# A change to a kernel

A Trainium2 kernel in raw Bass. Each change is traced through the code before it is run; then its result is given, and at the end why.

## The inputs

The reference program's inputs, by name, type and shape:

~~~text
L0_attn_x: float32 [2, 1024, 256]
L0_attn_Wq: float32 [256, 256]
L0_attn_Wk: float32 [256, 256]
L0_attn_Wv: float32 [256, 256]
L0_attn_Wo: float32 [256, 256]
L0_ffn_w_gate_up: float32 [2048, 256]
L0_ffn_w_down: float32 [256, 1024]
L1_attn_Wq: float32 [2048, 256]
L1_attn_Wk: float32 [512, 256]
L1_attn_Wv: float32 [512, 256]
L1_attn_Wo: float32 [256, 2048]
L1_attn_Wkc: float32 [32, 128]
L1_attn_Wgslc: float32 [16, 256]
L1_attn_Wgswa: float32 [16, 256]
L1_ffn_w_gate: float32 [1024, 256]
L1_ffn_w_up: float32 [1024, 256]
L1_ffn_w_down: float32 [256, 1024]
L2_attn_W_in: float32 [256, 4640]
L2_attn_b_in: float32 [4640]
L2_attn_conv_w: float32 [2560, 4]
L2_attn_conv_b: float32 [2560]
L2_attn_A_log: float32 [32]
L2_attn_D_param: float32 [32]
L2_attn_dt_bias: float32 [32]
L2_attn_norm_w: float32 [2048]
L2_attn_W_out: float32 [2048, 256]
L2_attn_b_out: float32 [256]
L2_attn_mup_vector: float32 [4640]
L2_ffn_w1: float32 [704, 256]
L2_ffn_w2: float32 [704, 256]
L2_ffn_w3: float32 [256, 704]
L3_attn_Ws: float32 [256, 32]
L3_attn_Wa: float32 [256, 32]
L3_attn_Wo: float32 [256, 256]
L3_attn_bo: float32 [256]
L3_ffn_router_w: float32 [256, 16]
L3_ffn_W1: float32 [16, 256, 512]
L3_ffn_W2: float32 [16, 512, 256]
~~~

## The kernel

This version passes the check below. Parts that the changes do not touch are left out, as marked.

~~~python
import numpy as np
from contextlib import ExitStack
import concourse.bass as bass
from concourse import mybir
F32 = mybir.dt.float32
U32 = mybir.dt.uint32
I32 = mybir.dt.int32
F32R = mybir.dt.float32r
ALU = mybir.AluOpType
ACT = mybir.ActivationFunctionType
AX = mybir.AxisListType
T = 2048
NT = 16
D = 256
NEG = -1.0e30
X0, XNT0, CONST0, WA0, WF0, WK0, EX0, END = 0, 4096, 8192, 9216, 22224, 28672, 52000, 53200
EW0 = END - 14 * 2048
R0 = END - 24832
SLOTS = (2 * T + 16 * 127) // 128
class Signal:
    def __init__(self, sem, base):
        self.sem, self.base = sem, base
class Waits:
    def __init__(self, engine):
        self.engine, self.had = engine, {}
    def wait_ge(self, signal, n):
        n = n + signal.base if n > 0 else 0
        if n > self.had.get(signal.sem.name, 0):
            self.had[signal.sem.name] = n
            self.engine.wait_ge(signal.sem, n)
class Slots:
    def __init__(self, n):
        self.n, self.at, self.freed = n, -1, [None] * n
    def take(self, name, count):
        self.at = (self.at + 1) % self.n
        before, self.freed[self.at] = self.freed[self.at], (name, count)
        return self.at, before
class Order:
    def __init__(self):
        self.steps, self.count, self.no = [], {}, {}
    def add(self, *step):
        n = self.count.get(step[0], 0)
        self.count[step[0]] = n + 1
        self.no[step] = n
        self.steps.append(step)
class Tally:
    def __init__(self):
        self.n, self.at = 0, {}
    def add(self, *key):
        self.n += 1
        self.at[key] = self.n
class Net:
    def __init__(self, nc, ctx, ins, outs):
        self.nc, self.ctx, self.ins, self.outs = nc, ctx, ins, outs
        with nc.sbuf_tensor("whole", [128, END], F32) as self.whole:
            pass
        self.front = ctx.enter_context(nc.sbuf_tensor("front", [128, R0], F32))
        with nc.sbuf_tensor("back", [128, END - R0], F32) as self.back:
            pass
        self.rounded = ctx.enter_context(nc.sbuf_tensor("rounded", [128, END - R0], F32R))
        self.PS = ctx.enter_context(nc.psum_tensor("ps", [128, 8, 512], F32))
# ... lines 62 to 66 left out
        self.ident = self.sb(CONST0, 128)
        self.mask = self.sb(CONST0 + 128, 128)
        self.ones = self.sb(CONST0 + 256, 128)
        self.eps = self.sb(CONST0 + 384, 1)
        self.misc = CONST0 + 400
    def flag(self, name, total):
        if name not in self.sems:
            self.sems[name] = self.ctx.enter_context(self.nc.semaphore(name))
            self.made[name] = 0
        base = self.made[name]
        self.made[name] += total
        return Signal(self.sems[name], base)
    def view(self, tensor, at, shape):
        n = int(np.prod(shape))
        assert 0 <= at and at + n <= tensor.shape[1]
        v = tensor[:, at:at + n]
        if len(shape) == 2:
            v = v.rearrange("p (a b) -> p a b", a=shape[0])
        elif len(shape) == 3:
            v = v.rearrange("p (a b c) -> p a b c", a=shape[0], b=shape[1])
        return v
    def sbr(self, at, *shape):
        return self.view(self.rounded, at - R0, shape)
    def sbw(self, at, *shape):
        return self.view(self.whole, at, shape)
    def sb(self, at, *shape):
        if at >= R0:
            return self.view(self.back, at - R0, shape)
        return self.view(self.front, at, shape)
# ... lines 96 to 100 left out
    def dve(self, e, w):
        pass
    def pool(self, e, w):
        pass
    def sp(self, e, w):
        pass
class Barrier(Stage):
    def __init__(self, net):
        self.all = net.flag("all_done", 4)
# ... lines 110 to 115 left out
    def dve(self, e, w):
        e.drain().then_inc(self.all.sem, 1)
        w.wait_ge(self.all, 4)
    def pool(self, e, w):
        e.drain().then_inc(self.all.sem, 1)
        w.wait_ge(self.all, 4)
    def sp(self, e, w):
        w.wait_ge(self.all, 4)
class Begin(Stage):
    def __init__(self, net):
        self.net = net
        self.x = net.flag("x_in", 16)
        self.blank = net.flag("blank", 2)
        self.const = net.flag("consts", 2)
# ... lines 130 to 133 left out
    def dve(self, e, w):
        w.wait_ge(self.const, 2)
        w.wait_ge(self.x, 16)
    def pool(self, e, w):
        k = self.net
        e.memset(k.ones, 1.0)
        e.memset(k.eps, 1e-5)
        e.memset(k.ident, 0.0).then_inc(self.blank.sem, 1)
        e.memset(k.mask, 0.0).then_inc(self.blank.sem, 1)
        w.wait_ge(self.blank, 2)
        e.affine_select(out=k.ident, in_=k.ident, compare_op=ALU.not_equal, fill=1.0, base=0, pattern=[[-1, 128]],
                        channel_multiplier=1).then_inc(self.const.sem, 1)
        e.affine_select(out=k.mask, in_=k.mask, compare_op=ALU.is_ge, fill=NEG, base=0, pattern=[[-1, 128]],
                        channel_multiplier=1).then_inc(self.const.sem, 1)
        w.wait_ge(self.const, 2)
# ... lines 149 to 157 stand in the diff
            e.dma_start(dst, self.net.ins[src]).then_inc(self.arrived.sem, 16)
class Norm(Stage):
    def __init__(self, net, XN=None, work=WK0):
        self.net, self.XN = net, XN
# ... lines 162 to 208 left out
class Ffn(Stage):
    def __init__(self, net, Wgu, Wd, load, work=WK0):
        self.net, self.Wgu, self.Wd, self.load = net, Wgu, Wd, load
        self.tmp = [net.sb(work + 512 * i, 512) for i in range(3)]
        self.H = [net.sb(work + 1536 + 4096 * i, 8, 512) for i in range(2)]
        self.order = Order()
        for tt in range(5):
# ... lines 216 to 227 left out
    def pe(self, e, w):
        PS, XNT = self.net.PS, self.net.XNT
        w.wait_ge(self.load.arrived, self.load.total)
        for step in self.order.steps:
# ... lines 232 to 261 left out
        X, PS = self.net.X, self.net.PS
        for step in self.order.steps:
# ... lines 264 to 277 left out
class Heads(Stage):
    def __init__(self, net, gates):
        self.net, self.gates = net, gates
        self.units = [(b, g, qt) for b in range(2) for g in range(4) for qt in range(8)]
        order = self.order = Order()
        order.add("v", 0)
        ready, rest, end = [], [], None
        for n, (b, g, qt) in enumerate(self.units):
# ... lines 286 to 313 left out
        bank = Slots(3)
        self.bank = {}
# ... lines 316 to 340 left out
        self.mk = s("a_masked", 256)
        self.mx = s("a_max", 256)
        self.ex = s("a_exp", 256)
        self.rc = s("a_recip", 256)
        self.rg = s("a_recip_gate", 256 if gates else 0)
        self.np = s("a_norm_pool", 192)
# ... lines 347 to 355 left out
        sb = net.sb
        self.Q = sb(WK0, 4, 1024)
        self.Kt = sb(WK0 + 4096, 1024)
        self.aT = sb(WK0 + 9216, 4, 1024)
        work = WK0 + (13568 if gates else 13312)
        self.P = [sb(work + 4096 * i, 4, 1024) for i in range(2)]
        self.PT = [sb(work + 8192 + 512 * i, 512) for i in range(3)]
# ... lines 363 to 371 left out
    def take(self, w, key):
        i, before = self.bank[key]
        if before:
            w.wait_ge(self.freed[before[0]], before[1])
        return self.net.PS[:, 4 + i, :]
# ... lines 377 to 380 left out
        qt = self.units[n][2]
# ... lines 382 to 387 left out
    def pe_turn(self, e, w, step):
        _, n, j = step
# ... lines 390 to 426 left out
    def dve_end(self, e, w, n, h):
# ... lines 428 to 436 left out
        if h == 3:
            w.wait_ge(self.rg if self.gates else self.rc, i + 1)
# ... lines 439 to 441 left out
    def pool_end(self, e, w, n, h):
        if h < 3:
            st, nk = self.st[n % 2], 128 * (self.units[n][2] + 1)
            w.wait_ge(self.rg if self.gates else self.rc, 4 * n + h + 1)
            r = 3 if self.gates else 2
            e.tensor_scalar(self.P[n % 2][:, h, :nk], self.P[n % 2][:, h, :nk], st[:, r, h:h + 1], 1.0, ALU.mult,
                            ALU.mult).then_inc(self.np.sem, 1)
    def dve_out(self, e, w, step):
        _, group, i = step
        m = self.order.no[step]
        x = self.net.X[:, (group // 4) * 8 + i:(group // 4) * 8 + i + 2, :]
# ... lines 453 to 490 stand in the diff
            at = [((i + 0.5) / len(l) * r, n, i) for n, (l, r) in enumerate(lists) for i in range(len(l))]
            for _, n, i in sorted(at):
                order.add(*lists[n][0][i])
        def proj(k):
            return [("proj", k, x, tt) for x in range(2) for tt in range(2)]
        def first(u):
            q = units[u][3]
            return [("s1", u, t, r, h) for t in range(4) for r in range(q + 1) for h in range(4)] + [("max", u), ("mt", u)]
        def second(u):
            out = []
# ... lines 501 to 508 stand in the diff
        order.add("kq", 1)
        for i in range(8):
            order.add("v", 0, i)
        merge((first(0), 1))
        for u in range(16):
            k = u // 4
            if u == 8:
                for i in range(8):
                    order.add("v", 1, i)
# ... lines 518 to 541 stand in the diff
                for i in range(2):
                    self.slot[step + (i,)] = ring.take("d", step + (i,))
                    p.add(*step, i)
                    d.add(*step, i)
# ... lines 546 to 558 stand in the diff
                    d.add("less", step[1])
                d.add("high", step[1])
                d.add(*step)
# ... lines 562 to 607 stand in the diff
                _, k, x, tt = step
                tok = slice(k // 2 * 1024 + tt * 512, k // 2 * 1024 + tt * 512 + 512)
                c = slice(k % 2 * 128, k % 2 * 128 + 128)
                for i in range(2):
# ... lines 612 to 614 left out
                    t.then_inc(P.sem, 1)
            elif kind == "v":
                _, b, i = step
# ... lines 618 to 621 left out
                t.then_inc(P.sem, 1)
            elif kind == "s1":
                _, u, t4, r, h = step
                q = self.units[u][3]
# ... lines 626 to 637 stand in the diff
                t.then_inc(P.sem, 1)
            elif kind == "mt":
                u = step[1]
# ... lines 641 to 697 stand in the diff
        w.wait_ge(self.load.arrived, self.load.total)
        for i in range(2):
            e.activation(self.W[0][i], self.W[0][i], ACT.Copy, scale=0.25).then_inc(self.scaled.sem, 1)
        for step in self.order.steps:
            kind = step[0]
            if kind == "proj":
# ... lines 704 to 727 stand in the diff
                elif u > 0:
                    w.wait_ge(self.products, self.pn["pv", u - 1, self.blocks(u - 1) - 2 + j])
                e.activation(self.PT[j % 2][:, 2 * a:2 * a + 2, c:512], PS[:, 2 * a:2 * a + 2, c:512],
# ... lines 731 to 740 stand in the diff
        for step in self.order.steps:
            kind = step[0]
            if kind == "proj":
                _, k, x, tt = step
                o = slice(tt * 512, tt * 512 + 512)
                w.wait_ge(self.products, self.pn[step + (0,)])
                if x or k:
                    before = (k, 0, tt) if x else (k - 1, 1, tt)
                    w.wait_ge(self.pooled, self.gn[("proj", *before)])
                e.tensor_tensor(self.ra[tt], self.bank(step + (0,)), self.Tc[:, o], ALU.mult).then_inc(D.sem, 1)
                w.wait_ge(self.products, self.pn[step + (1,)])
                if (k, x, tt) != (0, 0, 0):
                    before = (k, x, 0) if tt else (k, 0, 1) if x else (k - 1, 1, 1)
                    w.wait_ge(self.pooled, self.gn[("turn", *before)])
                e.tensor_tensor(self.rb, self.bank(step + (1,)), self.Ts[:, o], ALU.mult).then_inc(D.sem, 1)
            elif kind == "s1":
                _, u, t, r, h = step
                n = min(512, 128 * (4 * self.units[u][3] + t + 1) - 512 * r)
                w.wait_ge(self.products, self.pn[step])
                if u > 1:
                    w.wait_ge(D, self.dn["max", u - 2])
                e.tensor_reduce(self.nm[u % 2][:, r, t, h:h + 1], self.bank(step)[:, 0:n], AX.X, ALU.max,
                                negate=True).then_inc(D.sem, 1)
            elif kind == "max":
                u = step[1]
                nm = self.nm[u % 2]
                q = self.units[u][3]
                w.wait_ge(D, self.dn["s1", u, 3, q, 3])
# ... lines 769 to 809 stand in the diff
                _, k, x, tt = step
                o = slice(tt * 512, tt * 512 + 512)
                w.wait_ge(self.results, self.dn[step + (1,)])
# ... lines 813 to 829 stand in the diff
                z = step[1]
                k, s = z // 2, z % 2
# ... lines 832 to 847 stand in the diff
        self.Wq = sb(WA0, 2, 2048)
        self.Wk, self.Wv = sb(WA0 + 4096, 2, 512), sb(WA0 + 5120, 2, 512)
        self.Wo = sb(WA0 + 6144, 16, 256)
        self.Tc, self.Ts = sb(WA0 + 10240, 1024), sb(WA0 + 11264, 1024)
        self.Wg = sb(WA0 + 12288, 2, 32)
        self.tmp = [sb(EX0 + 512 * i, 512) for i in range(2)]
        self.V = sb(WK0 + 5120, 8, 512)
        self.G = sb(WK0 + 13312, 16, 16)
        self.sg = sb(WK0 + 13568, 16, 32)
        self.scale = float(np.float32(1.0) / np.sqrt(np.float32(128.0)))
        self.load = Load(net, "w_attn", [(self.Wq, "l1_wq"), (self.Wk, "l1_wk"), (self.Wv, "l1_wv"),
                                         (self.Wo, "l1_wo"), (self.Tc, "l1_tc"), (self.Ts, "l1_ts"),
                                         (self.Wg, "l1_wg")])
    def plan(self, net):
        Heads.__init__(self, net, True)
    def pe(self, e, w):
        net, PS, XNT = self.net, self.net.PS, self.net.XNT
# ... lines 865 to 871 left out
        for step in self.order.steps:
# ... lines 873 to 881 left out
            elif kind == "proj":
                G = step[1]
# ... lines 884 to 895 left out
            elif kind == "score":
                _, n, h = step
# ... lines 898 to 902 left out
            elif kind == "mul":
                _, n, j = step
# ... lines 905 to 911 left out
            elif kind == "out":
                _, G, i = step
# ... lines 914 to 921 left out
        PS = self.net.PS
# ... lines 923 to 927 left out
        for step in self.order.steps:
# ... lines 929 to 948 left out
        PS = self.net.PS
        w.wait_ge(self.sig, 16)
        e.tensor_tensor(self.G, self.sg[:, :, 0:16], self.sg[:, :, 16:32], ALU.add).then_inc(self.gate.sem, 1)
        for step in self.order.steps:
# ... lines 953 to 976 left out
        for step in self.order.steps:
# ... lines 978 to 992 left out
    def __init__(self, net):
        self.net = net
        self.zero = net.sb(CONST0 + 784, 128)
        self.blank = net.flag("clear_blank", 1)
        self.done = net.flag("clear_done", 16)
    def pool(self, e, w):
        e.memset(self.zero, 0.0).then_inc(self.blank.sem, 1)
# ... lines 1000 to 1005 left out
        self.net = net
        sb, m = net.sb, net.misc
# ... lines 1008 to 1012 left out
        self.sel = [net.sbr(R0 + 128 * i, 128) for i in range(2)]
# ... lines 1014 to 1029 left out
        self.pair = net.sbr(EX0 + 1056, 64)
# ... lines 1031 to 1039 left out
        self.load = Load(net, "w_attn", [(self.Win, "l2_win"), (self.Wout, "l2_wout"), (self.vec, "l2_vec"),
                                         (self.dv, "l2_dt"), (self.bout, "l2_bout")])
class MambaBias(Stage):
    def __init__(self, net, mem):
        self.net, self.mem = net, mem
        self.read = net.flag("b_read", 1)
    def dve(self, e, w):
        m = self.mem
        w.wait_ge(m.load.arrived, m.load.total)
        e.tensor_tensor(m.bm, m.bin, m.mup, ALU.mult)
        e.drain().then_inc(self.read.sem, 1)
    def pool(self, e, w):
        net, m = self.net, self.mem
        for i in range(4):
            e.tensor_copy(m.ident4[:, i * 128:i * 128 + 128], net.ident)
        w.wait_ge(m.load.arrived, m.load.total)
        w.wait_ge(self.read, 1)
        for i in range(NT):
            e.tensor_tensor(net.X[:, i, :], net.X[:, i, :], m.bout, ALU.add)
class MambaSteps(Stage):
    def __init__(self, net, mem):
        self.net, self.m = net, mem
# ... lines 1062 to 1071 left out
        self.high = s("d_high", 4)
    def pe(self, e, w):
        net, m = self.net, self.m
# ... lines 1075 to 1088 left out
        net, m = self.net, self.m
# ... lines 1090 to 1095 left out
        rows = net.sb(WK0 + 12304, 2048)
# ... lines 1097 to 1101 left out
        net, m = self.net, self.m
# ... lines 1103 to 1157 left out
    def pool(self, e, w):
        m, ident = self.m, self.net.ident
        e.memset(m.mhalf, -0.5)
        e.tensor_tensor(m.pair, ident[:, 0:64], ident[:, 64:128], ALU.add)
        e.memset(m.RAW[:, :, 0:3], 0.0)
class MambaScan(Stage):
    def __init__(self, net, mem):
        self.net, self.m = net, mem
        order = self.order = Order()
# ... lines 1167 to 1204 left out
        self.pn, self.an, self.dn, self.gn = p.at, a.at, d.at, g.at
        ring_a, ring_b = Slots(2), Slots(3)
        self.slot = {}
        for step in order.steps:
# ... lines 1209 to 1256 left out
        self.products = net.flag("m_products", p.n)
        self.activations = net.flag("m_activations", a.n)
        self.results = net.flag("m_dve_results", d.n)
        self.pooled = net.flag("m_pool_results", g.n)
        self.crep = [net.flag("m_crep%d" % i, 64 * 16) for i in range(2)]
        self.w12 = net.flag("w_ffn", 16)
    A, B, S, Y = (0, 1), (2, 3, 4), 7, (5, 6)
# ... lines 1264 to 1269 left out
    def take(self, w, key, banks):
        i, before = self.slot[key]
        if before:
            engine, freed = before
            if engine == "a":
                w.wait_ge(self.activations, self.an[freed])
            else:
                w.wait_ge(self.results, self.dn[freed])
        return self.net.PS[:, banks[i], :]
    def bank(self, key, banks):
        return self.net.PS[:, banks[self.slot[key][0]], :]
    def pe(self, e, w):
        net, m, P = self.net, self.m, self.products
        ident, XNT = net.ident, net.XNT
        S = net.PS[:, self.S, 0:256].rearrange("p (c d) -> p c d", c=4)
        for step in self.order.steps:
# ... lines 1286 to 1390 left out
        net, m, A = self.net, self.m, self.activations
        for step in self.order.steps:
# ... lines 1393 to 1433 left out
    def dve(self, e, w):
        net, m, D = self.net, self.m, self.results
        S = net.PS[:, self.S, 0:256].rearrange("p (c d) -> p c d", c=4)
        for step in self.order.steps:
# ... lines 1438 to 1532 left out
        net, m, G = self.net, self.m, self.pooled
        for step in self.order.steps:
# ... lines 1535 to 1573 left out
        for step in self.order.steps:
# ... lines 1575 to 1590 left out
        self.net, self.m, self.scan = net, mem, scan
# ... lines 1592 to 1596 left out
        self.high = net.flag("q_high", 8)
        self.sum = net.flag("q_sum", 3)
# ... lines 1599 to 1601 left out
        self.low = net.flag("q_low", 3)
# ... lines 1603 to 1614 left out
        net, m, st = self.net, self.m, self.st
# ... lines 1616 to 1632 left out
    def pool(self, e, w):
        for i in range(8):
            tt, k = i // 2, i % 2
            tok = slice(tt * 512, tt * 512 + 512)
            w.wait_ge(self.high, i + 1)
            e.tensor_tensor(self.XL[:, k, tok], self.net.XNT[:, k, tok], self.XH[:, k, tok], ALU.subtract)
# ... lines 1639 to 1641 left out
    def __init__(self, net, q, work=WA0):
        self.net, self.q = net, q
# ... lines 1644 to 1646 left out
        self.order = Order()
        for tt in range(5):
# ... lines 1649 to 1659 left out
    def rows(f):
        return 64 if f == 5 else 128
    def pe(self, e, w):
        PS, q = self.net.PS, self.q
        XP = (q.XH, q.XL)
        for step in self.order.steps:
# ... lines 1666 to 1703 left out
        X, PS = self.net.X, self.net.PS
        for step in self.order.steps:
# ... lines 1706 to 1719 left out
    def pool(self, e, w):
        for n in range(24):
            tt, f = n // 6, n % 6
            r = self.rows(f)
            w.wait_ge(self.hi, n + 1)
            w.wait_ge(self.d, 2 * (tt - 1))
            e.tensor_tensor(self.H[tt % 2][:r, 1, f, :], self.prod[n % 3][:r, :], self.H[tt % 2][:r, 0, f, :],
                            ALU.subtract).then_inc(self.lo.sem, 1)
class Memory3:
    def __init__(self, net):
        sb = net.sb
        P0 = WA0
        self.Wsa = sb(P0, 2, 64)
        self.Wo = sb(P0 + 128, 2, 256)
# ... lines 1734 to 1744 left out
        self.load = Load(net, "w_attn", [(self.Wsa, "l3_wsa"), (self.Wo, "l3_wo"), (self.bo, "l3_bo"),
                                         (self.Wr, "l3_wr")])
# ... lines 1747 to 1749 left out
    def __init__(self, net, first, last, signal=None):
        self.net, self.first, self.last = net, first, last
        self.arrived = signal or net.flag("w_experts", 32 * 16)
        self.after = None
# ... lines 1754 to 1761 left out
    def __init__(self, net, mem):
        self.net, self.m = net, mem
        self.read = net.flag("b_read", 1)
    def dve(self, e, w):
        e.drain().then_inc(self.read.sem, 1)
    def pool(self, e, w):
        X = self.net.X
        w.wait_ge(self.m.load.arrived, self.m.load.total)
        w.wait_ge(self.read, 1)
        for i in range(NT):
            e.tensor_tensor(X[:, i, :], X[:, i, :], self.m.bo, ALU.add)
class Router(Stage):
    def __init__(self, net, mem, clear):
        self.net, self.m, self.clear = net, mem, clear
        MW, sb = mem.MW, net.sb
        self.tables = [sb(MW + 256 * i, 16, 16) for i in range(6)]
        self.base = sb(MW + 1536, 17, 16)
# ... lines 1779 to 1787 left out
        self.blank = s("r_blank", 1)
# ... lines 1789 to 2055 left out
    def pool(self, e, w):
        m = self.m
        if self.b == 1:
            for i in range(NT):
                for n in range(2):
                    e.indirect_dma_start(m.YT[:, n, i, :], None, self.net.yg,
                                         m.row(n, i)).then_inc(self.got[i // 4].sem, 16)
# ... lines 2063 to 2156 left out
class Stored(Stage):
    def __init__(self, net, experts):
        self.x = experts
    def pool(self, e, w):
        for i in range(3):
            w.wait_ge(self.x.out[i], 16 * len(range(i, SLOTS, 3)))
class End(Stage):
    def __init__(self, net):
        self.net = net
        self.out = net.flag("out", 16)
    def sp(self, e, w):
        e.dma_start(self.net.outs["out"], self.net.X).then_inc(self.out.sem, 16)
        w.wait_ge(self.out, 16)
def stages(net):
# ... lines 2171 to 2180 stand in the diff
    out += [clear, h.load, f, Norm(net), Barrier(net)]
    h.plan(net)
    out += [h, Barrier(net), Ffn(net, Wgu, Wd, f), Barrier(net)]
    m = Mamba(net)
# ... lines 2185 to 2198 left out
def build(nc, ins, outs):
    with ExitStack() as ctx:
# ... lines 2201 to 2204 left out
        def _(e):
# ... lines 2206 to 2209 left out
        def _(e):
# ... lines 2211 to 2214 left out
        def _(e):
# ... lines 2216 to 2219 left out
        def _(e):
# ... lines 2221 to 2224 left out
        def _(e):
# ... lines 2226 to 2228 left out
def kmajor(w):
    k, n = w.shape
    return np.ascontiguousarray(w.reshape(k // 128, 128, n).transpose(1, 0, 2))
# ... lines 2232 to 2235 left out
def layout(i):
    a = {}
    a["x"] = np.ascontiguousarray(i["L0_attn_x"].reshape(16, 128, 256).transpose(1, 0, 2))
    h = np.arange(16)[:, None] * 16
    turned = (h + np.concatenate([np.arange(8, 16), np.arange(8)])[None]).ravel()
    a["l0_wq"] = kmajor(i["L0_attn_Wq"].T)
    a["l0_wqs"] = kmajor(i["L0_attn_Wq"].T[:, turned])
# ... lines 2243 to 2251 stand in the diff
    a["l0_wgu"] = kmajor(i["L0_ffn_w_gate_up"].T)
    a["l0_wd"] = kmajor(i["L0_ffn_w_down"].T)
    a["l1_wq"] = kmajor(i["L1_attn_Wq"].T)
    a["l1_wk"] = kmajor(i["L1_attn_Wk"].T)
# ... lines 2256 to 2284 left out
def kernel(**inputs):
# ... lines 2286 to 2290 left out
    ins = {k: nc.dram_tensor(k, v.shape, mybir.dt.from_np(v.dtype), kind="ExternalInput").ap()
           for k, v in arrays.items()}
    outs = {"out": nc.dram_tensor("out", (128, 16, 256), F32, kind="ExternalOutput").ap()}
# ... lines 2294 to 2296 left out
~~~

## The check

Each version is built for the chip and then run in the instruction-level simulator with its race detector on. The run must end, and the outputs must be finite and agree with the reference within bounds. A version can fail by a data race, a semaphore race, a deadlock, NaN or inf, wrong values, a read of memory that it has not written, or a refusal by the build. The simulator fills memory that was never written with NaN and refuses most reads of bytes that still belong to an earlier tile.

## Change 1, to the kernel above

~~~diff
--- before.py
+++ after.py
@@ -149,9 +149,9 @@
     def sp(self, e, w):
         e.dma_start(self.net.X, self.net.ins["x"]).then_inc(self.x.sem, 16)
 class Load(Stage):
-    def __init__(self, net, name, pairs):
+    def __init__(self, net, name, pairs, more=0):
         self.net, self.pairs = net, pairs
-        self.total = 16 * len(pairs)
+        self.total = 16 * (len(pairs) + more)
         self.arrived = net.flag(name, self.total)
     def sp(self, e, w):
         for dst, src in self.pairs:
@@ -453,38 +453,58 @@
         w.wait_ge(self.ou, m + 1)
         e.tensor_tensor(x, x, self.net.PS[:, 4 + self.bank[step][0], :].rearrange("p (a b) -> p a b", a=2),
                         ALU.add).then_inc(self.ox.sem, 1)
+class Zeros0(Stage):
+    def __init__(self, net, heads):
+        self.net, self.h = net, heads
+        self.blank = net.flag("z_blank", 1)
+        self.done = net.flag("z_done", 1)
+    def dve(self, e, w):
+        e.memset(self.h.KS.bitcast(F32), 0.0).then_inc(self.blank.sem, 1)
+        w.wait_ge(self.blank, 1)
+        for i in range(4):
+            e.memset(self.h.KS[32 * i:32 * i + 2, :, i, :].bitcast(F32), 1.0)
+    def pool(self, e, w):
+        net, h = self.net, self.h
+        e.memset(h.V, 0.0)
+        e.memset(h.M.bitcast(F32), 0.0)
+        e.tensor_copy(h.identr, net.ident)
+        e.tensor_copy(h.maskr, net.mask)
+        for i in range(4):
+            e.memset(h.QS[:, i // 2, 2 * (i % 2):2 * (i % 2) + 2, :].bitcast(F32), 0.0)
+        e.drain().then_inc(self.done.sem, 1)
+        w.wait_ge(self.done, 1)
+        e.memset(h.V[:, :, 0:272].rearrange("p j (h c) -> p j h c", h=16)[:, :, :, 16:17], 1.0)
 class Heads0(Stage):
     def __init__(self, net):
         self.net = net
         sb, sbr = net.sb, net.sbr
         self.W = [[sb(WA0 + 512 * (2 * i + j), 2, 256) for j in range(2)] for i in range(2)]
         self.Wv = sb(WA0 + 2048, 2, 256)
-        self.Wo = sb(WA0 + 2560, 4, 256)
-        self.Tc, self.Ts = (sb(WA0 + 3584 + 1024 * i, 1024) for i in range(2))
-        self.aT = sb(WA0 + 5632, 4, 1024)
-        self.Os = [sb(WA0 + 9728 + 512 * i, 512) for i in range(2)]
-        self.rc = sb(WA0 + 10752, 512)
-        self.ra = [sb(WA0 + 11264 + 512 * i, 512) for i in range(2)]
-        self.rb = sb(WA0 + 12288, 512)
+        self.Wo = sb(WA0 + 2560, 2, 256)
+        self.Tc, self.Ts = (sb(WA0 + 3072 + 1024 * i, 1024) for i in range(2))
+        self.Wd = sb(WA0 + 3072, 8, 256)
+        self.a = sb(WA0 + 5120, 8, 256)
+        self.aT = sb(WA0 + 7168, 2, 2, 128)
+        self.Os = [sb(WA0 + 7680 + 512 * i, 512) for i in range(2)]
+        self.ra = [sb(WA0 + 8704 + 512 * i, 512) for i in range(2)]
+        self.rb = sb(WA0 + 9728, 512)
+        self.V = sb(WA0 + 10240, 8, 288)
+        self.rc = sb(WA0 + 12544, 4, 4)
+        self.low = [sb(WF0 + 4096 + 1024 * i, 1024) for i in range(2)]
         self.nm = [sb(net.misc + 32 * i, 2, 4, 4) for i in range(2)]
         at = WK0
-        self.QS = [sbr(at + 4096 * i, 2, 1024) for i in range(2)]
-        self.KS = [sbr(at + 4096 * i + 2048, 2, 1024) for i in range(2)]
-        self.half = [[sbr(at + 8192 + 1024 * (2 * i + j), 1024) for j in range(2)] for i in range(2)]
-        self.plain = [sbr(at + 4096 * i, 2, 2, 1024).bitcast(F32) for i in range(2)]
-        self.source = [[x.bitcast(F32) for x in pair] for pair in self.half]
-        self.MT = [sbr(at + 12288 + 512 * i, 512) for i in range(2)]
-        self.M = sbr(at + 13312, 4, 128)
-        self.Mf = self.M.bitcast(F32)
-        self.V = sb(at + 13824, 8, 16, 32)
-        self.PT = [sb(at + 17920 + 2048 * i, 4, 512) for i in range(2)]
-        at += 22016
-        self.identr, self.maskr, self.maskt, self.onesr = (sbr(at + 128 * i, 128) for i in range(4))
-        self.sel, self.mk = sb(at + 512, 128), sb(at + 640, 128)
+        self.QS = net.view(net.rounded, at - R0, (8, 1024)).rearrange("p (s h) t -> p s h t", s=2)
+        self.KS = net.view(net.rounded, at + 8192 - R0, (8, 1024)).rearrange("p (s h) t -> p s h t", s=2)
+        self.high = [sbr(at + 16384 + 1024 * i, 1024) for i in range(2)]
+        self.M = sbr(at + 18432, 4, 4, 32)
+        self.identr, self.maskr = (sbr(at + 18944 + 128 * i, 128) for i in range(2))
+        self.work = at + 19200
+        self.PT = [sb(at + 19200 + 2048 * i, 4, 512) for i in range(2)]
         self.load = Load(net, "w_attn", [(self.W[0][0], "l0_wq"), (self.W[0][1], "l0_wqs"), (self.W[1][0], "l0_wk"),
                                          (self.W[1][1], "l0_wks"), (self.Wv, "l0_wv"), (self.Wo, "l0_wo"),
                                          (self.Tc, "l0_tc"), (self.Ts, "l0_ts")])
-    def plan(self, net):
+    def plan(self, net, ffn):
+        self.ffn = ffn
         order = self.order = Order()
         units = self.units = [(b, G, z, q) for b in range(2) for G in range(2) for z, q in ((0, 0), (0, 1), (1, 1), (1, 0))]
         def merge(*lists):
@@ -501,8 +521,8 @@
             for j in range(self.blocks(u)):
                 out += [("s2", u, j, 0)] + [("pv", u, j - 1)] * (j > 0) + [("s2", u, j, 1)]
             return out + [("pv", u, j), ("o", u)]
-        def tail(u):
-            return [("sum", u), ("fin", u)]
+        def outs(b):
+            return [(kind, b, i) for i in (0, 2, 4, 6) for kind in ("at", "out")]
         for s in proj(0):
             order.add(*s)
         order.add("kq", 0)
@@ -518,24 +538,24 @@
             lists = [(second(u), 1)]
             if u < 15:
                 lists.append((first(u + 1), 0.85))
-            if u > 0:
-                lists.append((tail(u - 1), 0.6))
+            if u == 8:
+                lists.append(([("ot", 7)] + outs(0), 1))
+            elif u > 0:
+                lists.append(([("ot", u - 1)], 0.6))
             if k < 3 and u % 4 in (1, 2):
                 lists.append((proj(k + 1)[2 * (u % 4) - 2:2 * (u % 4)], 0.9))
-            if u == 8:
-                lists.append(([("out", 0, i) for i in (0, 2, 4, 6)], 1.6))
             merge(*lists)
             if k < 3 and u % 4 == 2:
                 order.add("kq", 2 * k + 2)
             if k < 3 and u % 4 == 3:
                 order.add("kq", 2 * k + 3)
-        for s in tail(15) + [("out", 1, i) for i in (0, 2, 4, 6)]:
+        order.add("ot", 15)
+        for s in outs(1):
             order.add(*s)
         p, a, d, g = Tally(), Tally(), Tally(), Tally()
         self.pn, self.an, self.dn, self.gn = p.at, a.at, d.at, g.at
         ring = Slots(3)
         self.slot = {}
-        g.add("zeros")
         for step in order.steps:
             kind = step[0]
             if kind == "proj":
@@ -546,13 +566,23 @@
                 a.add(*step)
                 g.add("turn", *step[1:])
                 g.add(*step)
-            elif kind in ("v", "mt"):
+            elif kind in ("v", "at"):
                 self.slot[step] = ring.take("a", step)
                 p.add(*step)
                 a.add(*step)
-            elif kind in ("s1", "sum", "out"):
+            elif kind == "mt":
+                self.slot[step] = ring.take("ad", step)
+                p.add(*step)
+                a.add(*step)
+                d.add(*step)
+            elif kind in ("s1", "out"):
                 self.slot[step] = ring.take("d", step)
                 p.add(*step)
+                d.add(*step)
+            elif kind == "ot":
+                self.slot[step] = ring.take("d", step)
+                p.add(*step)
+                d.add("recip", step[1])
                 d.add(*step)
             elif kind == "max":
                 if units[step[1]][3]:
@@ -562,46 +592,44 @@
             elif kind == "s2":
                 p.add(*step)
                 a.add(*step)
+                if self.cut(*step[1:3]) is not None:
+                    g.add(*step)
             elif kind == "pv":
                 p.add(*step)
             elif kind == "o":
                 a.add(*step)
-            elif kind == "fin":
-                g.add(*step)
         self.products = net.flag("a_products", p.n)
         self.activations = net.flag("a_activations", a.n)
         self.results = net.flag("a_dve_results", d.n)
         self.pooled = net.flag("a_pool_results", g.n)
-        self.moved = [net.flag("a_set%d" % i, 4 * 32 * 16) for i in range(2)]
+        self.moved = [net.flag("a_set%d" % i, 4 * 36 * 16) for i in range(2)]
         self.scaled = net.flag("a_wq_scaled", 2)
     def blocks(self, u):
         return 4 * self.units[u][3] + 4
-    @staticmethod
-    def first_of(z):
-        return z // 2 * 4 + z % 2 * 2
-    def set_of(self, u):
-        return u // 2
+    def cut(self, u, j):
+        c = j - 4 * self.units[u][3]
+        return None if c < 0 else c * 128
+    def begin(self, u, j):
+        return self.cut(u, j) or 0
     def take(self, w, key):
         i, before = self.slot[key]
         if before:
-            if before[0] == "a":
+            if "a" in before[0]:
                 w.wait_ge(self.activations, self.an[before[1]])
-            else:
+            if "d" in before[0]:
                 w.wait_ge(self.results, self.dn[before[1]])
         return self.net.PS[:, 5 + i, :]
     def bank(self, key):
         return self.net.PS[:, 5 + self.slot[key][0], :]
-    @staticmethod
-    def rows(h):
-        return slice(64 * (h % 2) + 32 * (h // 2), 64 * (h % 2) + 32 * (h // 2) + 32)
     def wait_set(self, w, u):
-        z = self.set_of(u)
-        w.wait_ge(self.moved[z % 2], 512 * (z // 2 + 1))
+        z = u // 2
+        w.wait_ge(self.moved[z % 2], 576 * (z // 2 + 1))
+    def last(self, kind, u):
+        return (kind, u, self.blocks(u) - 1) + ((1,) if kind == "s2" else ())
     def pe(self, e, w):
         net, PS, XNT, P = self.net, self.net.PS, self.net.XNT, self.products
         w.wait_ge(self.load.arrived, self.load.total)
         w.wait_ge(self.scaled, 2)
-        w.wait_ge(self.pooled, self.gn["zeros",])
         for step in self.order.steps:
             kind = step[0]
             if kind == "proj":
@@ -626,12 +654,11 @@
                 nk = 128 * (4 * q + t4 + 1)
                 n = min(512, nk - 512 * r)
                 last = 512 * r + n == nk
-                f = slice(64 * (h % 2), 64 * (h % 2) + 64)
-                s = self.set_of(u) % 2
+                s = u // 2 % 2
+                qt = slice((4 * q + t4) * 128, (4 * q + t4) * 128 + 128)
                 o = self.take(w, step)
                 self.wait_set(w, u)
-                qt = slice((4 * q + t4) * 128, (4 * q + t4) * 128 + 128)
-                t = e.matmul(o[:, 0:n], self.QS[s][f, h // 2, qt], self.KS[s][f, h // 2, 512 * r:512 * r + n], start=True,
+                t = e.matmul(o[:, 0:n], self.QS[:, s, h, qt], self.KS[:, s, h, 512 * r:512 * r + n], start=True,
                              stop=not last, skip_group_check=True)
                 if last:
                     t = e.matmul(o[:, n - 128:n], self.identr, self.maskr, start=False, stop=True, skip_group_check=True)
@@ -641,57 +668,64 @@
                 o = self.take(w, step)
                 w.wait_ge(self.results, self.dn["max", u])
                 for i in range(4):
-                    t = e.transpose(o[:, i * 128:i * 128 + 128], self.Mf[:, i, :], net.ident)
+                    t = e.transpose(o[:, i * 128:i * 128 + 128],
+                                    self.M[:, i].rearrange("p h c -> p (h c)").bitcast(F32), net.ident)
                 t.then_inc(P.sem, 1)
             elif kind == "s2":
                 _, u, j, a = step
                 q = self.units[u][3]
-                s = self.set_of(u) % 2
-                c = max(0, j - 4 * q) * 128
+                s = u // 2 % 2
+                c = self.begin(u, j)
                 if j > 0:
                     w.wait_ge(self.activations, self.an["s2", u, j - 1, a])
                 elif u > 0:
                     w.wait_ge(self.activations, self.an["s2", u - 1, self.blocks(u - 1) - 1, a])
                 w.wait_ge(self.activations, self.an["mt", u])
+                w.wait_ge(self.results, self.dn["mt", u])
                 for h in (2 * a, 2 * a + 1):
-                    f = slice(64 * (h % 2), 64 * (h % 2) + 64)
-                    e.matmul(PS[:, h, c:512], self.KS[s][f, a, j * 128:j * 128 + 128],
-                             self.QS[s][f, a, q * 512 + c:q * 512 + 512], start=True, stop=False, skip_group_check=True)
-                for h in (2 * a, 2 * a + 1):
-                    f = self.rows(h)
-                    t = e.matmul(PS[:, h, c:512], self.onesr[f, :], self.MT[u % 2][f, c:512], start=False,
-                                 stop=j < 4 * q, skip_group_check=True)
-                if j >= 4 * q:
-                    for h in (2 * a, 2 * a + 1):
-                        t = e.matmul(PS[:, h, c:c + 128], self.identr, self.maskt, start=False, stop=True,
-                                     skip_group_check=True)
+                    t = e.matmul(PS[:, h, c:512], self.KS[:, s, h, j * 128:j * 128 + 128],
+                                 self.QS[:, s, h, q * 512 + c:q * 512 + 512], start=True, stop=True)
                 t.then_inc(P.sem, 1)
             elif kind == "pv":
                 _, u, j = step
                 b, G, z, q = self.units[u]
-                c = max(0, j - 4 * q) * 128
-                w.wait_ge(self.activations, self.an["s2", u, j, 1])
+                c = self.begin(u, j)
+                if self.cut(u, j) is None:
+                    w.wait_ge(self.activations, self.an["s2", u, j, 1])
+                else:
+                    w.wait_ge(self.pooled, self.gn["s2", u, j, 1])
                 w.wait_ge(self.activations, self.an["v", b, 7])
                 if u > 0:
                     w.wait_ge(self.activations, self.an["o", u - 1])
                 for h in range(4):
-                    t = e.matmul(PS[32 * h:32 * h + 32, 4, c:512], self.V[:, j, 8 * G + 4 * z + h, :],
-                                 self.PT[j % 2][:, h, c:512], start=(j == 0), stop=(j == self.blocks(u) - 1),
-                                 skip_group_check=True)
+                    v = 17 * (8 * G + 4 * z + h)
+                    t = e.matmul(PS[32 * h:32 * h + 32, 4, c:512], self.V[:, j, v:v + 32], self.PT[j % 2][:, h, c:512],
+                                 start=(j == 0), stop=(j == self.blocks(u) - 1), skip_group_check=True)
                 t.then_inc(P.sem, 1)
-            elif kind == "sum":
+            elif kind == "ot":
                 u = step[1]
                 o = self.take(w, step)
                 w.wait_ge(self.activations, self.an["o", u])
-                e.matmul(o, self.sel, self.Os[u % 2], start=True, stop=True).then_inc(P.sem, 1)
+                for i in range(4):
+                    t = e.transpose(o[:, i * 128:i * 128 + 128], self.Os[u % 2][:, i * 128:i * 128 + 128], net.ident)
+                t.then_inc(P.sem, 1)
+            elif kind == "at":
+                _, b, i = step
+                o = self.take(w, step)
+                w.wait_ge(self.results, self.dn["ot", 8 * b + 7])
+                for j in range(2):
+                    for k in range(2):
+                        c = (2 * j + k) * 128
+                        t = e.transpose(o[:, c:c + 128], self.a[:, i + j, k * 128:k * 128 + 128], net.ident)
+                t.then_inc(P.sem, 1)
             elif kind == "out":
                 _, b, i = step
                 o = self.take(w, step)
-                w.wait_ge(self.pooled, self.gn["fin", 8 * b + 7])
+                w.wait_ge(self.activations, self.an["at", b, i])
                 for j in range(2):
-                    for k in range(4):
-                        t = e.matmul(o[:, j * 256:j * 256 + 256], self.aT[:, k, (i + j) * 128:(i + j) * 128 + 128],
-                                     self.Wo[:, k, :], start=(k == 0), stop=(k == 3))
+                    for k in range(2):
+                        t = e.matmul(o[:, j * 256:j * 256 + 256], self.aT[:, j, k, :], self.Wo[:, k, :], start=(k == 0),
+                                     stop=(k == 1))
                 t.then_inc(P.sem, 1)
     def act(self, e, w):
         PS, A = self.net.PS, self.activations
@@ -704,24 +738,26 @@
                 _, k, x, tt = step
                 w.wait_ge(self.pooled, self.gn["turn", k, x, tt])
                 if k > 0:
-                    w.wait_ge(self.moved[1], 512 * k)
-                e.activation(self.half[x][0][:, tt * 512:tt * 512 + 512], self.ra[tt], ACT.Copy).then_inc(A.sem, 1)
+                    w.wait_ge(self.moved[1], 576 * k)
+                e.activation(self.high[x][:, tt * 512:tt * 512 + 512], self.ra[tt], ACT.Copy).then_inc(A.sem, 1)
             elif kind == "v":
                 _, b, i = step
                 w.wait_ge(self.products, self.pn[step])
                 if b > 0:
-                    w.wait_ge(self.products, self.pn["pv", 7, self.blocks(7) - 1])
-                e.activation(self.V[:, i, :, 0:16], self.bank(step)[:, 0:256].rearrange("p (h d) -> p h d", h=16),
-                             ACT.Copy).then_inc(A.sem, 1)
+                    w.wait_ge(self.products, self.pn[self.last("pv", 7)])
+                e.activation(self.V[:, i, 0:272].rearrange("p (h c) -> p h c", h=16)[:, :, 0:16],
+                             self.bank(step)[:, 0:256].rearrange("p (h d) -> p h d", h=16), ACT.Copy).then_inc(A.sem, 1)
             elif kind == "mt":
                 u = step[1]
+                q = self.units[u][3]
                 w.wait_ge(self.products, self.pn[step])
-                if u > 1:
-                    w.wait_ge(self.products, self.pn["s2", u - 2, self.blocks(u - 2) - 1, 1])
-                e.activation(self.MT[u % 2], self.bank(step), ACT.Copy).then_inc(A.sem, 1)
+                for h in range(2):
+                    t = e.activation(self.QS[32 * h:32 * h + 2, u // 2 % 2, h, q * 512:q * 512 + 512],
+                                     self.bank(step)[32 * h:32 * h + 2, :], ACT.Copy)
+                t.then_inc(A.sem, 1)
             elif kind == "s2":
                 _, u, j, a = step
-                c = max(0, j - 4 * self.units[u][3]) * 128
+                c = self.begin(u, j)
                 w.wait_ge(self.products, self.pn[step])
                 if j > 1:
                     w.wait_ge(self.products, self.pn["pv", u, j - 2])
@@ -731,10 +767,16 @@
                              ACT.Exp).then_inc(A.sem, 1)
             elif kind == "o":
                 u = step[1]
-                w.wait_ge(self.products, self.pn["pv", u, self.blocks(u) - 1])
+                w.wait_ge(self.products, self.pn[self.last("pv", u)])
                 if u > 1:
-                    w.wait_ge(self.pooled, self.gn["fin", u - 2])
+                    w.wait_ge(self.products, self.pn["ot", u - 2])
                 e.activation(self.Os[u % 2], PS[:, 4, :], ACT.Copy).then_inc(A.sem, 1)
+            elif kind == "at":
+                _, b, i = step
+                w.wait_ge(self.products, self.pn[step])
+                if (b, i) != (0, 0):
+                    w.wait_ge(self.products, self.pn[("out", b, i - 2) if i else ("out", 0, 6)])
+                e.activation(self.aT.rearrange("p j k c -> p (j k c)"), self.bank(step), ACT.Copy).then_inc(A.sem, 1)
     def dve(self, e, w):
         D, X = self.results, self.net.X
         w.wait_ge(self.load.arrived, self.load.total)
@@ -769,41 +811,41 @@
                 if q:
                     e.tensor_tensor(nm[:, 0], nm[:, 0], nm[:, 1], ALU.min).then_inc(D.sem, 1)
                     w.wait_ge(D, self.dn["less", u])
-                w.wait_ge(self.pooled, self.gn["zeros",])
                 if u > 0:
                     w.wait_ge(self.products, self.pn["mt", u - 1])
-                m = self.M.rearrange("p t (e a c) -> p t a e c", e=2, a=2)
-                n = nm[:, 0].rearrange("p t (a e) -> p t a e", a=2)
-                e.tensor_copy(m[:, :, :, :, 0], n).then_inc(D.sem, 1)
+                e.tensor_copy(self.M[:, :, :, 0], nm[:, 0]).then_inc(D.sem, 1)
                 w.wait_ge(D, self.dn["high", u])
-                e.tensor_tensor(m[:, :, :, :, 1], n, m[:, :, :, :, 0], ALU.subtract).then_inc(D.sem, 1)
-            elif kind == "sum":
+                e.tensor_tensor(self.M[:, :, :, 1], nm[:, 0], self.M[:, :, :, 0], ALU.subtract).then_inc(D.sem, 1)
+            elif kind == "mt":
                 u = step[1]
+                q = self.units[u][3]
+                w.wait_ge(self.products, self.pn[step])
+                for h in range(2, 4):
+                    t = e.tensor_copy(self.QS[32 * h:32 * h + 2, u // 2 % 2, h, q * 512:q * 512 + 512],
+                                      self.bank(step)[32 * h:32 * h + 2, :])
+                t.then_inc(D.sem, 1)
+            elif kind == "ot":
+                u = step[1]
+                b, G, z, q = self.units[u]
+                o = self.bank(step).rearrange("p (t h c) -> p t h c", t=4, h=4)
                 w.wait_ge(self.products, self.pn[step])
                 if u > 0:
-                    w.wait_ge(self.pooled, self.gn["fin", u - 1])
-                e.reciprocal(self.rc, self.bank(step)).then_inc(D.sem, 1)
+                    w.wait_ge(D, self.dn["ot", u - 1])
+                e.reciprocal(self.rc, o[:, :, :, 16]).then_inc(D.sem, 1)
+                w.wait_ge(D, self.dn["recip", u])
+                if b > 0:
+                    w.wait_ge(self.products, self.pn["at", 0, 6])
+                c = 64 * (2 * G + z)
+                e.tensor_tensor(self.a[:, 4 * q:4 * q + 4, c:c + 64].rearrange("p t (h d) -> p t h d", h=4),
+                                o[:, :, :, 0:16], self.rc.unsqueeze(3).broadcast_to([128, 4, 4, 16]),
+                                ALU.mult).then_inc(D.sem, 1)
             elif kind == "out":
                 _, b, i = step
                 x = X[:, b * 8 + i:b * 8 + i + 2, :]
                 w.wait_ge(self.products, self.pn[step])
                 e.tensor_tensor(x, x, self.bank(step).rearrange("p (a b) -> p a b", a=2), ALU.add).then_inc(D.sem, 1)
     def pool(self, e, w):
-        net, G = self.net, self.pooled
-        e.memset(self.V[:, :, :, 16:17], 1.0)
-        e.memset(self.V[:, :, :, 17:32], 0.0)
-        e.memset(self.Mf, 0.0)
-        e.tensor_copy(self.identr, net.ident)
-        e.tensor_copy(self.maskr, net.mask)
-        e.tensor_copy(self.onesr, net.ones)
-        e.tensor_copy(self.sel.rearrange("p (a b) -> p a b", a=4), net.ident[:, 16:128:32].unsqueeze(2).broadcast_to(
-            [128, 4, 32]))
-        e.memset(self.mk, 0.0)
-        e.drain()
-        e.affine_select(out=self.mk, in_=self.mk, compare_op=ALU.is_ge, fill=NEG, base=0, pattern=[[1, 128]],
-                        channel_multiplier=-1)
-        e.drain()
-        e.tensor_copy(self.maskt, self.mk).then_inc(G.sem, 1)
+        G = self.pooled
         for step in self.order.steps:
             kind = step[0]
             if kind == "proj":
@@ -813,17 +855,15 @@
                 e.tensor_tensor(self.ra[tt], self.ra[tt], self.rb, ALU.add).then_inc(G.sem, 1)
                 w.wait_ge(self.activations, self.an[step])
                 if k > 0:
-                    w.wait_ge(self.moved[1], 512 * k)
-                e.tensor_tensor(self.half[x][1][:, o], self.ra[tt], self.half[x][0][:, o],
-                                ALU.subtract).then_inc(G.sem, 1)
-            elif kind == "fin":
-                u = step[1]
-                b, gh, z, q = self.units[u]
-                w.wait_ge(self.results, self.dn["sum", u])
-                if b > 0:
-                    w.wait_ge(self.products, self.pn["out", 0, 6])
-                e.tensor_tensor(self.aT[:, 2 * gh + z, q * 512:q * 512 + 512], self.Os[u % 2], self.rc,
-                                ALU.mult).then_inc(G.sem, 1)
+                    w.wait_ge(self.moved[1], 576 * k)
+                e.tensor_tensor(self.low[x][:, o], self.ra[tt], self.high[x][:, o], ALU.subtract).then_inc(G.sem, 1)
+            elif kind == "s2" and self.cut(*step[1:3]) is not None:
+                _, u, j, a = step
+                c = self.cut(u, j)
+                p = self.PT[j % 2][:, 2 * a:2 * a + 2, c:c + 128]
+                w.wait_ge(self.activations, self.an[step])
+                e.affine_select(out=p, in_=p, compare_op=ALU.is_ge, fill=0.0, base=0, pattern=[[0, 2], [1, 128]],
+                                channel_multiplier=-1).then_inc(G.sem, 1)
     def sp(self, e, w):
         for step in self.order.steps:
             if step[0] == "kq":
@@ -832,16 +872,19 @@
                 w.wait_ge(self.pooled, self.gn["proj", k, 1, 1])
                 w.wait_ge(self.activations, self.an["proj", k, 1, 1])
                 if z > 1:
-                    u = self.first_of(z - 2) + 1
-                    w.wait_ge(self.products, self.pn["s2", u, self.blocks(u) - 1, 1])
+                    w.wait_ge(self.products, self.pn[self.last("s2", 2 * z - 3)])
                 for h in range(4):
                     f = slice(16 * (4 * s + h), 16 * (4 * s + h) + 16)
+                    q, k = (x[:, s, h, :].bitcast(F32) for x in (self.QS, self.KS))
+                    high = [x.bitcast(F32) for x in self.high]
                     for i in range(4):
-                        r = slice(64 * (h % 2) + 16 * i, 64 * (h % 2) + 16 * i + 16)
-                        e.dma_start(self.plain[s][r, 0, h // 2, :],
-                                    self.source[0][i // 2][f, :]).then_inc(self.moved[s].sem, 16)
-                        e.dma_start(self.plain[s][r, 1, h // 2, :],
-                                    self.source[1][i % 2][f, :]).then_inc(self.moved[s].sem, 16)
+                        r = slice((64 if h < 2 else 0) + 16 * i, (64 if h < 2 else 0) + 16 * i + 16)
+                        e.dma_start(q[r, :], (high[0], self.low[0])[i // 2][f, :]).then_inc(self.moved[s].sem, 16)
+                        e.dma_start(k[r, :], (high[1], self.low[1])[i % 2][f, :]).then_inc(self.moved[s].sem, 16)
+                    e.dma_start(q[32 * h:32 * h + 2, :], q[32 * h + 2:32 * h + 4, :]).then_inc(self.moved[s].sem, 16)
+            elif step == ("ot", 13):
+                w.wait_ge(self.results, self.dn["proj", 3, 1, 1, 1])
+                e.dma_start(self.Wd, self.net.ins["l0_wd"]).then_inc(self.ffn.arrived.sem, 16)
 class Heads1(Heads):
     def __init__(self, net):
         sb = net.sb
@@ -2171,10 +2214,10 @@
     out = [Begin(net)]
     h = Heads0(net)
     Wgu, Wd = net.sb(WF0, 2, 2048), net.sb(WF0 + 4096, 8, 256)
-    f = Load(net, "w_ffn", [(Wgu, "l0_wgu"), (Wd, "l0_wd")])
-    out += [h.load, f, Norm(net), Barrier(net)]
-    h.plan(net)
-    out += [h, Barrier(net), Ffn(net, Wgu, Wd, f), Barrier(net)]
+    f = Load(net, "w_ffn", [(Wgu, "l0_wgu")], 1)
+    out += [h.load, f, Zeros0(net, h), Norm(net, work=h.work), Barrier(net)]
+    h.plan(net, f)
+    out += [h, Barrier(net), Ffn(net, Wgu, h.Wd, f), Barrier(net)]
     clear = Clear(net)
     h = Heads1(net)
     f = Load(net, "w_ffn", [(Wgu, "l1_wgu"), (Wd, "l1_wd")])
@@ -2243,9 +2286,7 @@
     a["l0_wk"] = kmajor(i["L0_attn_Wk"].T)
     a["l0_wks"] = kmajor(i["L0_attn_Wk"].T[:, turned])
     a["l0_wv"] = kmajor(i["L0_attn_Wv"].T)
-    wo = np.zeros((16, 32, 256), np.float32)
-    wo[:, :16, :] = i["L0_attn_Wo"].T.reshape(16, 16, 256)
-    a["l0_wo"] = kmajor(wo.reshape(512, 256))
+    a["l0_wo"] = kmajor(i["L0_attn_Wo"].T)
     c, s = rope(1024, 16)
     a["l0_tc"] = np.tile(np.concatenate([c, c]), (8, 1))
     a["l0_ts"] = np.tile(np.concatenate([-s, s]), (8, 1))
~~~

### Trace

1. Hunks in order.
 - `Load` gains `more`, which raises only `total`.
 - `Zeros0` is new: it fills `KS`, `QS`, `V`, `M`, `identr` and `maskr`, with flags `z_blank` and `z_done`.
 - `Heads0` gets a new layout. `plan` replaces `sum`/`fin` by `ot` and `at`.
 - Tallies change: `mt` counts on ACT and DVE, diagonal `s2` counts on Pool, and `moved` becomes 4*36*16.
 - PE: full 128-row score products, no mask in `s2`, `V` stepped by 17, transposes for `ot` and `at`.
 - ACT and DVE: each copies half of `mt` into `QS`. DVE also normalises into `a`.
 - Pool: `low`, plus `affine_select` on `PT`. SP: nine DMAs per head, plus a late load of `Wd`.
 - `stages` passes `work=h.work` and `h.Wd`. `layout` makes `l0_wo` plain.

2. Space. Offsets from WA0: `Tc`/`Ts` 3072–5120, `a` to 7168, `aT` to 7680, `Os` to 8704, `ra` to 9728, `rb` to 10240, `V` 8*288 to 12544, `rc` to 12560. The region holds 22224-9216 = 13008 columns. `low` starts at 22224+4096 and ends at 28368, exactly R0, so it stays in `front` and clear of `Wgu`. From WK0: `QS` 8192, `KS` to 16384, `high` to 18432, `M` to 18944, `identr`/`maskr` to 19200, `PT` to 23296. That ends at column 51968, below END = 53200. Norm's scratch now starts at 47872, with 5328 columns left. Its allocation lines are left out, so its size is not judged.

3. Are the constants written before use? DVE zeroes `KS`, waits `blank`, then writes ones on rows 32i:32i+2 of head i. Pool's drain and `done` wait separate the zero fill of `V` from the ones in column 16. The `Barrier` drains both engines before `Heads0`, so the removed `zeros` waits are covered. Norm's scratch starts after the last filled column outside WA0.

4. Contents of the 128 rows. Heads 0 and 1 put data in rows 64–127, heads 2 and 3 in rows 0–63. The maximum rows 32h, 32h+1 are 0, 32, 64 and 96, always in the opposite half. Other `QS` rows are zero. `s1` needs rows 32h:32h+2 to be zero. The ninth DMA copies rows 32h+2:32h+4 over them; could that source be written by an earlier DMA still in flight? For h=2 it is rows 66–67 while data goes to 0–63; for h=0 it is rows 2–3 while data goes to 64–127. The source stays zero from `Zeros0`, so no DMA-to-DMA dependency exists.

5. `moved`: 4 heads * (8+1) = 36 DMAs, 576 per fill. `wait_set` for u=0 asks 576, for u=6 (z=3) 1152 on set 1, for u=15 (z=7) 2304, the flag's total. Every wait is for a full fill. Can the next fill of a set mix in? Fill z waits for the last `s2` of unit 2z-3; z=2 gives unit 1 and z=7 gives unit 11. PE waited the earlier fill before those products, so increments do not mix.

6. Is `high`/`low` overwritten while a set-0 DMA still reads it? Projection k waits only `moved[1]` 576*k, and DMA completion is not FIFO. But `proj(k+1)` comes after `first(4k)` on PE, which waited `moved[0]`. DVE waits for that product, Pool for DVE, ACT for Pool. Both overwrites follow it. `low` is plain F32, yet it is the residue of a rounded number, and both halves are moved as F32 bytes as before; a short residue should survive fp32r.

7. `mt`. `M[:, t, h, 0:2]` transposes to bank rows 32h and 32h+1. ACT copies h=0,1 (quadrants 0 and 1), DVE h=2,3 (quadrants 2 and 3), possibly at once from one bank. Is this a bank collision? The Trainium skill's PSUM page says a collision is per bank and 32-partition quadrant, and that different quadrants of one bank ran clean. The two `QS` destinations differ too. `ring.take("ad", step)` makes the next owner wait for both engines, and `s2` waits for `an["mt", u]` and `dn["mt", u]`.

8. Does the `mt` write hit `QS` columns still needed by `s1`? It writes only the q half of unit u. `max` waits for all `s1` of u, and PE's transpose waits for `max`. Unit u+1 in the same set uses the other half. The row supplies -max as high and low parts against the two ones of `KS`. Good.

9. Unmasked `s2`: u=0, j=0 has cut 0; j=3 has cut 384; for q=1, j=3 has no cut and j=7 has 384. `affine_select` keeps column minus partition >= 0, with keys on partitions, as causality needs. `pv` waits for Pool's a=1 count, behind a=0, and Pool waited for ACT. ACT's reuse of `PT` waits for `pv`. Could `exp` overflow above the diagonal before the select zeroes it? The maximum covers causal entries only, so a gap above about 88 would be needed. The projected inputs are normalised and Wq is scaled by 0.25; this is unlikely but depends on data.

10. `pv`: v = 17*(8G+4z+h) is at most 255, and 255+32 = 287 fits 288. Output row 16 is the sum; rows 17–31 are next-head products, finite and unused. The last head's tail is zero. The four outputs lie in separate quadrants, so `start` does not clear a neighbour. `V` for b=1 is written after `pv` of unit 7, and its ones are kept because only 0:16 is copied.

11. `ot`: transposed columns are `(t h c)`. `rc` reads c=16 and the product reads c 0:16, with one PSUM input. The `recip` wait orders the same-engine read. Channel offset 64*(2G+z) matches 16*(8G+4z). For b=1 the write waits for `at` (0,6), placed in the u=8 merge while `ot` 8 is in u=9. ACT's `o` u waits for `ot` u-2, already earlier: o 9 waits for ot 7 from u=8.

12. `at`/`out`: slots (2j+k)*128 agree with `aT[:, j, k, :]`. `at` (1,0) waits for `out` (0,6). `Wo` is [128,2,256], the same as `kmajor` of a 256-row array. Each j's accumulation ends before the next one's start.

13. Deadlock? All engines walk one order. Each new wait names an earlier step, or this step on an engine upstream: PE `pv` on Pool `s2`, Pool on ACT, ACT on PE `s2`. Ring claims follow the same order. No cycle appears. Tally additions match increments: `mt` one each on ACT and DVE, `ot` two on DVE, `at` one on PE and one on ACT.

14. `Wd` goes over `Tc`/`Ts`. SP waits for DVE's last projection result (3,1,1,1), made in u=10 before `ot` 13. `w_ffn` totals 16*(1+1) = 32: one increment from `Wgu`, one from this DMA, and `Ffn.pe` waits for 32. The later flag use starts at base 32. The local `k` reused inside the SP head loop is not read again there.

15. Weighing: no certain fault is found. The riskiest new access is the shared `mt` bank, closed by the quadrant split and the `"ad"` slot. Remaining doubt lies with the unmasked exponentials and Norm's unseen scratch size. A pass is forecast.

Verdict before the run: it passes the check (chance of passing: 79 in 100).

### Result

The version passed the check. It also gave the right result on a Trainium2 chip.

## Why change 1 passed

A near version failed with a data race:

~~~text
RaceCondition: Serialization hazard (Pool instruction with Q7 core 2 writing SBUF partitions 32-47 then Pool instruction with Q7 core 0 writing SBUF partitions 32-47): the earlier instruction is Pool instruction #20 and engine Pool is only synchronized with Pool instructions through #19 when the current instruction issues; two Q7 cores both reading, or both writing, the same 16 SBUF partitions at the same time can corrupt data and hang the Pool engine (seen on trn2 hardware). Make the Pool engine wait for the earlier instruction's completion before it issues the current one.
Earlier instruction:
[cut]
~~~

From that version to this one:

~~~diff
--- before.py
+++ after.py
@@ -457,8 +457,11 @@
     def __init__(self, net, heads):
         self.net, self.h = net, heads
-        self.blank = net.flag("z_blank", 2)
+        self.blank = net.flag("z_blank", 1)
         self.done = net.flag("z_done", 1)
     def dve(self, e, w):
         e.memset(self.h.KS.bitcast(F32), 0.0).then_inc(self.blank.sem, 1)
+        w.wait_ge(self.blank, 1)
+        for i in range(4):
+            e.memset(self.h.KS[32 * i:32 * i + 2, :, i, :].bitcast(F32), 1.0)
     def pool(self, e, w):
         net, h = self.net, self.h
@@ -469,10 +472,7 @@
         for i in range(4):
             e.memset(h.QS[:, i // 2, 2 * (i % 2):2 * (i % 2) + 2, :].bitcast(F32), 0.0)
-        e.drain().then_inc(self.blank.sem, 1)
-        w.wait_ge(self.blank, 2)
+        e.drain().then_inc(self.done.sem, 1)
+        w.wait_ge(self.done, 1)
         e.memset(h.V[:, :, 0:272].rearrange("p j (h c) -> p j h c", h=16)[:, :, :, 16:17], 1.0)
-        for i in range(4):
-            e.memset(h.KS[32 * i:32 * i + 2, :, i, :].bitcast(F32), 1.0)
-        e.drain().then_inc(self.done.sem, 1)
 class Heads0(Stage):
     def __init__(self, net):
@@ -539,10 +539,10 @@
             if u < 15:
                 lists.append((first(u + 1), 0.85))
-            if u > 0:
+            if u == 8:
+                lists.append(([("ot", 7)] + outs(0), 1))
+            elif u > 0:
                 lists.append(([("ot", u - 1)], 0.6))
             if k < 3 and u % 4 in (1, 2):
                 lists.append((proj(k + 1)[2 * (u % 4) - 2:2 * (u % 4)], 0.9))
-            if u == 8:
-                lists.append((outs(0), 1.6))
             merge(*lists)
             if k < 3 and u % 4 == 2:
~~~

The easiest place to break was the start-up fill in `Zeros0`. `KS` needs ones on rows `32 * i:32 * i + 2`, and a Pool instruction counts its Q7 cores from the operand's start partition.

In the near version Pool did this. After the wait on `blank` it issued the full-height `V` ones memset, then `KS[32 * i:32 * i + 2]`, with no wait between them. For i=1 the start is 32, so core 0 writes in the 32-47 block, while core 2 of a start-0 memset serves the same block. The message names those cores and partitions. Its instruction #20 is likely the `V` ones memset, the first compute after the drain and wait; the message does not name the buffers.

The rule comes from the message. The Trainium skill's GPSIMD page adds that consecutive Pool instructions are no barrier between cores.

Here the offset memsets run on DVE, behind `w.wait_ge(self.blank, 1)`, which orders them after the zero fill of `KS`. Every Pool operand printed in `Zeros0` starts at partition 0, so each block stays with one core. `e.drain().then_inc(self.done.sem, 1)` and its wait order the two fills of `V`. The following `Barrier` orders both engines' fills before `Heads0`.

The trace in hindsight. The forecast was right. The pass rested mainly on steps 5, 7 and 13. Step 3 covered `Zeros0` but checked only fill order; it never asked which Q7 core serves which partitions, the risk the near run exposed. Step 13 was right but brief: the list `[("ot", 7)] + outs(0)` keeps `ot` 7 ahead of `at` (0,0), whose PE wait needs its result. Step 2 left Norm's scratch size to left-out lines; the build settles it. Step 6's "should survive" and step 9's "unlikely" were guesses; the pass settles them for the test inputs only.

To carry over. When constant fills on Pool use operands with different start partitions, check which Q7 core serves each 16-partition block and require a completion wait between instructions that give one block to different cores, even if they write different buffers.
